# A change to a kernel

A Trainium2 kernel in raw Bass. Each change is traced through the code before it is run; then its result is given, and at the end why.

## The inputs

The reference program's inputs, by name, type and shape:

~~~text
L0_attn_a_u: float32 [2, 512, 256]
L0_attn_a_W_in: float32 [1288, 256]
L0_attn_a_conv_w: float32 [768, 1, 4]
L0_attn_a_conv_b: float32 [768]
L0_attn_a_dt_bias: float32 [8]
L0_attn_a_A_log: float32 [8]
L0_attn_a_D: float32 [8]
L0_attn_a_norm_w: float32 [512]
L0_attn_a_W_out: float32 [256, 512]
L0_attn_b_Wq: float32 [256, 256]
L0_attn_b_bq: float32 [256]
L0_attn_b_Wk: float32 [256, 256]
L0_attn_b_bk: float32 [256]
L0_attn_b_Wv: float32 [256, 256]
L0_attn_b_bv: float32 [256]
L0_attn_b_Wo: float32 [256, 256]
L0_attn_b_bo: float32 [256]
L0_attn_b_pk: float32 [1, 4, 256]
L0_attn_b_pv: float32 [1, 4, 256]
L0_ffn_Wr: float32 [256, 8]
L0_ffn_br: float32 [8]
L0_ffn_W1: float32 [256, 1024]
L0_ffn_b1: float32 [1024]
L0_ffn_W2: float32 [1024, 256]
L0_ffn_b2: float32 [256]
L0_ffn_A1: float32 [8, 16, 256]
L0_ffn_B1: float32 [8, 1024, 16]
L0_ffn_A2: float32 [8, 16, 1024]
L0_ffn_B2: float32 [8, 256, 16]
~~~

## The kernel

This version passes the check below. Parts that the changes do not touch are left out, as marked.

~~~python
import math
from contextlib import ExitStack
import concourse.bass as bass
from concourse import mybir
P = 128
BATCH, SEQ, DM = 2, 512, 256
TPB = SEQ // P
NT = BATCH * TPB
KD = DM // P
EPS = 1e-5
DI, DS, NH, HD, DCONV = 512, 128, 8, 64, 4
CD = DI + 2 * DS
# ... lines 13 to 15 left out
AH, AD, PRE, TOPK = 16, 16, 4, 64
SLOT = 32
QT = AH * SLOT // P
KT = AH * AD // P
HPT = P // SLOT
# ... lines 21 to 27 stand in the diff
SHIFT = 2.0
DIAG = P + PRE
NE, RK, FF = 8, 16, 1024
# ... lines 31 to 43 left out
R_DTB, R_AL, R_D, R_BR, R_B2, R_BV, R_BO = 0, 8, 16, 24, 32, 288, 544
# ... lines 45 to 48 left out
    def sb(name, shape, dt=F32):
        return ctx.enter_context(nc.sbuf_tensor(name, shape, dt))
    T = Tiles()
    T.x = sb("x", [P, NT, DM])
    T.xn = sb("xn", [P, NT, DM])
    T.xnT = sb("xnT", [P, BATCH, KD, SEQ])
    T.ln_st = sb("ln_st", [P, NT, 6])
    T.ln_mv = sb("ln_mv", [P, NT, 2])
    T.ln_ve = sb("ln_ve", [P, NT])
    T.ln_r = sb("ln_r", [P, NT])
    T.cols = sb("cols", [P, NCOL])
    T.rows = sb("rows", [P, NROW])
    T.wq = sb("wq", [P, KD, AH * SLOT])
    T.wk = sb("wk", [P, KD, DM])
    T.wv = sb("wv", [P, KD, DM])
    T.wo = sb("wo", [P, KD, DM])
    T.pre_k = sb("pre_k", [P, KT, PRE])
    T.w_ra = sb("w_ra", [P, KD, NE + P])
    T.w1 = sb("w1", [P, KD, FF])
    T.b1l = sb("b1l", [P, FF])
    T.w2a = sb("w2a", [P, FT, DM + P])
    T.b2l = sb("b2l", [P, DM])
    T.ident = sb("ident", [P, P])
    T.ones = sb("ones", [P, P])
    T.upto = sb("upto", [P, P])
    T.after = sb("after", [P, P])
    T.half = sb("half", [P, NT])
    T.iota16 = sb("iota16", [P, DEPTH])
    T.iota8 = T.iota16[:, 0:NE]
    T.minus1 = sb("minus1", [P, GH])
    T.blocks = sb("blocks", [P, P])
    T.tab = sb("tab", [P, TPB, 4])
    T.ident_b = sb("ident_b", [P, P], BF16)
    T.mask_b = sb("mask_b", [P, DIAG], BF16)
    T.ps = ctx.enter_context(nc.psum_tensor("ps", [P, 8, 512], F32))
    return T
def start_up(nc, T, d):
    with ExitStack() as ctx:
# ... lines 87 to 110 left out
        with nc.Block() as block:
            @block.sync
            def _(sp):
                for dst, src in loads:
                    sp.dma_start(dst, src).then_inc(s_load, 16)
                for dst, src in later_loads:
                    sp.dma_start(dst, src).then_inc(T.s_later, 16)
                sp.wait_ge(s_load, 16 * len(loads))
            @block.gpsimd
            def _(pool):
# ... lines 121 to 161 left out
        def sem(name):
            return ctx.enter_context(nc.semaphore(f"{tag}_{name}"))
        self.T = T
# ... lines 165 to 172 left out
        T, lo, hi = self.T, b * TPB, (b + 1) * TPB
# ... lines 174 to 185 left out
        T, lo, hi = self.T, b * TPB, (b + 1) * TPB
# ... lines 187 to 189 left out
        T = self.T
# ... lines 191 to 197 left out
        T = self.T
# ... lines 199 to 202 left out
        def sb(name, shape, dt=F32):
            return ctx.enter_context(nc.sbuf_tensor("m_" + name, shape, dt))
        def sem(name):
            return ctx.enter_context(nc.semaphore("m_" + name))
        ps = T.ps
# ... lines 208 to 212 left out
        v, rl, na, u, s1, s2, s3, s4, dts, a, dw, _ = [sm[:, i, :] for i in range(12)]
# ... lines 214 to 257 left out
        s_y = sem("y")
# ... lines 259 to 448 left out
            def link(ins):
                done[0] += 1
                ins.then_inc(s_dve, 1)
                dve.wait_ge(s_dve, done[0])
# ... lines 453 to 549 left out
def ffn(nc, T, tag, out=None):
    with ExitStack() as ctx:
        def sb(name, shape, dt=F32):
            return ctx.enter_context(nc.sbuf_tensor(f"{tag}_{name}", shape, dt))
        def sem(name):
            return ctx.enter_context(nc.semaphore(f"{tag}_{name}"))
        ps = T.ps
        lg = sb("lg", [P, NT, NE])
        top = sb("top", [P, NT, NE])
        idx = sb("idx", [P, NT, NE], U32)
        idf = sb("idf", [P, NT, NE])
        neg = sb("neg", [P, NT])
# ... lines 562 to 583 left out
        s_neg = sem("neg")
# ... lines 585 to 588 left out
        s_h0 = sem("h0")
# ... lines 590 to 593 left out
        s_wide = sem("wide")
        s_wTp = sem("wTp")
        s_wT = sem("wT")
        s_rank = sem("rank")
# ... lines 598 to 603 left out
        RT, HB, DN, TP, RK_ACC = (0, 1, 2, 3), (6, 7, 2, 3), (6, 7), 4, (0, 1)
# ... lines 605 to 731 left out
        def _(dve):
            done = [0]
            def link(ins):
                done[0] += 1
                ins.then_inc(s_dve, 1)
                dve.wait_ge(s_dve, done[0])
            def route(b):
                own = slice(b * TPB, (b + 1) * TPB)
# ... lines 740 to 766 left out
            for b in range(BATCH):
# ... lines 768 to 793 left out
                for f in range(FT):
# ... lines 795 to 802 left out
                    dve.tensor_tensor(mixT[:, f, :], part[:, i % 2, 0, :], part[:, i % 2, 1, :],
                                      ALU.add).then_inc(s_mix, 1)
                dve.wait_ge(s_rank, 2 * (b + 1))
# ... lines 806 to 810 left out
                dve.tensor_tensor(t2T[:, :], part[:, 0, 0, :], part[:, 0, 1, :], ALU.add).then_inc(s_t2T, 1)
                dve.wait_ge(s_t2T, b + 1)
                for t in range(TPB):
# ... lines 814 to 817 left out
                    dve.tensor_tensor(T.x[:, g, :], ps[:, DN[t % 2], 0:DM], xa[:, t, :], ALU.add).then_inc(s_x, 1)
            dve.wait_ge(s_x, NT)
        @block.sync
        def _(sp):
            if out is not None:
                for g in range(NT):
                    b, t = divmod(g, TPB)
                    sp.wait_ge(s_x, g + 1)
                    sp.dma_start(out[b, t * P:(t + 1) * P, :], T.x[:, g, :]).then_inc(s_out, 16)
                sp.wait_ge(s_out, 16 * NT)
def attention(nc, T):
    with ExitStack() as ctx:
        def sb(name, shape, dt=F32):
            return ctx.enter_context(nc.sbuf_tensor("a_" + name, shape, dt))
        def sem(name):
            return ctx.enter_context(nc.semaphore("a_" + name))
        ps = T.ps
        WMAX = SEQ + PRE
        ROUNDS = TOPK // 8
        VW = SLOT
# ... lines 838 to 845 stand in the diff
        mom1 = sb("mom1", [P, TPB, AH])
        mom2 = sb("mom2", [P, TPB, AH])
        sd = sb("sd", [P, TPB, AH])
        tmp = sb("tmp", [P, TPB, AH])
        shift = sb("shift", [P, TPB, AH])
        thr0 = sb("thr0", [P, TPB, AH])
        gain = sb("gain", [P, TPB, AH])
        y = sb("y", [P, YR, GH, WMAX])
# ... lines 854 to 862 stand in the diff
        c2 = sb("c2", [P, 2, GH])
        w = sb("w", [P, 8, GH])
        off0 = sb("off0", [P, 2, GH])
        move = sb("move", [P, 2, GH])
        thr1 = sb("thr1", [P, 2, GH])
        thr2 = sb("thr2", [P, 2, GH])
        below = sb("below", [P, GH, WMAX])
        m16 = sb("m16", [P, 2, GH, DEPTH])
# ... lines 871 to 873 left out
        thr = sb("thr", [P, 2, 2, GH])
        bad = sb("bad", [P, 2, GH + 1])
# ... lines 876 to 883 stand in the diff
        o = sb("o", [P, TPB, DM])
        oT = qT[:, :, 0:DM].rearrange("p t (k c) -> p t k c", k=KD)
        xa = qT[:, :, DM:2 * DM]
# ... lines 887 to 889 left out
        s_qkT = sem("qkT")
        s_v = sem("v")
        s_vs = sem("vs")
        s_one = sem("one")
# ... lines 894 to 902 left out
        s_sd = sem("sd")
# ... lines 904 to 910 stand in the diff
        s_thr1 = sem("thr1")
        s_thr2 = sem("thr2")
# ... lines 913 to 924 stand in the diff
        s_vt = sem("vt")
        s_pv = sem("pv")
# ... lines 927 to 933 left out
        s_gen = sem("gen")
        s_ht = sem("ht")
        s_low = sem("low")
        block = ctx.enter_context(nc.Block())
        QB, VB = (2, 3, 4, 5), (6, 7)
        KTB, GB, QTB, QGB = (2, 3), (4, 5), (2, 3), ((6, 7), (0, 1))
        SC, TB, HT, OB = (2, 4), (6, 7), 1, 0
        FB, FO = (2, 3, 4, 5), (6, 7)
        GPT = AH // GH
# ... lines 943 to 953 stand in the diff
            return (place_of(g)[1] + 1) * P + PRE
        def banks(g, u):
            if width(g) <= SEQ:
# ... lines 957 to 963 stand in the diff
        def _(pe):
            def project(b):
# ... lines 966 to 968 left out
                for i in range(KT + QT):
                    wt, m = (T.wk, i) if i < KT else (T.wq, i - KT)
                    if i >= 4:
                        pe.wait_ge(s_qkT, b * (KT + QT) + i - 3)
# ... lines 973 to 976 left out
                for t in range(TPB):
                    if t >= 2:
                        pe.wait_ge(s_vs, b * TPB + t - 1)
# ... lines 980 to 983 left out
                pe.wait_ge(s_qkT, (b + 1) * (KT + QT))
            def moments(b):
# ... lines 986 to 1002 left out
                pe.wait_ge(s_vs, (b + 1) * TPB)
                for t in range(TPB):
# ... lines 1005 to 1014 left out
                    for m in range(QT):
                        q = qT[:, m, t * P:(t + 1) * P]
                        pe.matmul(ps[:, QGB[t % 2][0], m * P:(m + 1) * P], q, gram[:, m % KT, :], start=True, stop=True)
                        last = pe.matmul(ps[:, QGB[t % 2][1], m * HPT:(m + 1) * HPT], q, k_sum[:, m % KT, :],
# ... lines 1019 to 1070 stand in the diff
                if g:
                    pe.wait_ge(s_on, g)
                pe.transpose(ps[:, OB, 0:P], ohT[:, :], T.ident[:, :]).then_inc(s_back, 1)
            def turn_tokens(n):
                t = n % TPB
                pe.wait_ge(s_on, (n // TPB + 1) * GPB)
# ... lines 1077 to 1088 left out
            for b in range(BATCH):
                project(b)
# ... lines 1091 to 1111 stand in the diff
                    finish(n)
                pe.wait_ge(s_x, (b + 1) * TPB)
        @block.scalar
        def _(act):
            act.activation(bqs[:, :], T.cols[:, C_BQ:C_BQ + QT], ACT.Copy, scale=AD ** -0.5).then_inc(s_bqs, 1)
            act.wait_ge(s_bqs, 1)
            def project(b):
                norm.scalar(act, b)
                for i in range(KT + QT):
                    m = i if i < KT else i - KT
                    act.wait_ge(s_qk, b * (KT + QT) + i + 1)
                    if i >= KT:
                        ins = act.activation(qT[:, m, :], ps[:, QB[i % 4], :], ACT.Identity, bias=bqs[:, m:m + 1],
                                             scale=AD ** -0.5)
                    else:
# ... lines 1127 to 1135 stand in the diff
                for t in range(TPB):
                    act.wait_ge(s_qt, b * TPB + t + 1)
                    if t >= 2:
                        act.wait_ge(s_mom, b * TPB + t - 1)
                    act.activation(q_tok[:, t % 2, :], ps[:, QTB[t % 2], :], ACT.Copy).then_inc(s_qtok, 1)
                act.wait_ge(s_var, b + 1)
                act.activation(tmp[:, :, :], sd[:, :, :], ACT.Sqrt).then_inc(s_sd, 1)
            def count(g, n, bias, out, done, used):
                if g >= 2:
                    act.wait_ge(used, g - 1)
                if g:
                    act.wait_ge(done, g * GH)
                for u in range(GH):
# ... lines 1149 to 1174 stand in the diff
                    act.wait_ge(s_back, g)
                act.activation(ohT[:, :], ps[:, HT, 0:P], ACT.Copy).then_inc(s_ohT, 1)
            def turn_out(n):
                act.wait_ge(s_oTp, n + 1)
                act.activation(oT[:, n % TPB, :, :], ps[:, FB[n % TPB], 0:DM].rearrange("p (k t) -> p k t", k=KD),
# ... lines 1180 to 1203 stand in the diff
        def _(pool):
            done = [0]
            def link(ins):
                done[0] += 1
# ... lines 1208 to 1217 stand in the diff
                    pool.wait_ge(s_y, b * GPB * GH)
                    pool.wait_ge(s_c0, b * GPB * GH)
                link(pool.tensor_tensor(tmp[:, :, :], mom1[:, :, :], mom1[:, :, :], ALU.mult))
                link(pool.tensor_tensor(sd[:, :, :], mom2[:, :, :], tmp[:, :, :], ALU.subtract))
                pool.tensor_scalar(sd[:, :, :], sd[:, :, :], 1e-20, None, ALU.max).then_inc(s_var, 1)
                pool.wait_ge(s_sd, b + 1)
                pool.tensor_scalar(thr0[:, :, :], tmp[:, :, :], SHIFT, None, ALU.mult)
                pool.tensor_tensor(gain[:, :, :], tmp[:, :, :], T.tab[:, :, 1:2].to_broadcast([P, TPB, AH]), ALU.mult)
                link(pool.tensor_tensor(sd[:, :, :], tmp[:, :, :], T.tab[:, :, 0:1].to_broadcast([P, TPB, AH]),
# ... lines 1227 to 1239 stand in the diff
                off1, diff, square, far, rise, least, over, step = (w[:, i, :] for i in range(8))
                link(pool.tensor_scalar(off1, c1[:, q, :], float(2 * AIM - width(g)), None, ALU.add))
                pool.tensor_tensor(diff, off1, off0[:, q, :], ALU.subtract)
# ... lines 1243 to 1250 left out
                link(pool.tensor_tensor(step, step, over, ALU.mult))
                if g >= 2:
# ... lines 1253 to 1258 stand in the diff
                if t * P + 1 + PRE <= TOPK:
                    pool.tensor_scalar(thr[:, q, 0, :], thr[:, q, 0, :], T.tab[:, t, 2:3], T.tab[:, t, 3:4], ALU.mult,
# ... lines 1261 to 1286 stand in the diff
            def signal(ins):
                done[0] += 1
                ins.then_inc(s_dve, 1)
            def link(ins):
                signal(ins)
                dve.wait_ge(s_dve, done[0])
            def moments(b):
# ... lines 1294 to 1301 left out
                for t in range(TPB):
# ... lines 1303 to 1309 left out
                    link(dve.scalar_tensor_tensor(prod[:, :], ps[:, QGB[t % 2][0], :], 1.0 / SEQ, q_tok[:, t % 2, :],
                                                  ALU.mult, ALU.mult))
# ... lines 1312 to 1350 stand in the diff
                if stage == 0:
                    dve.wait_ge(s_m16, (g + 1) * GH)
                    dve.wait_ge(s_c2, (g + 1) * GH)
                    ins = dve.tensor_tensor(place[:, :, :], rank[:, t, :].unsqueeze(1).to_broadcast(shape),
                                            c2[:, q, :].unsqueeze(2).to_broadcast(shape), ALU.is_equal)
                    signal(ins)
                dve.wait_ge(s_dve, done[0])
                if stage == 1:
                    for n in range(2):
                        ins = dve.tensor_tensor(picked[:, n, :, :], place[:, :, :], m16[:, q, :, n:n + DEPTH - 1],
                                                ALU.mult)
# ... lines 1362 to 1368 stand in the diff
                    dve.scalar_tensor_tensor(bad[:, q, 0:GH], thr[:, q, 1, :], 0.0, thr[:, q, 0, :], ALU.max, ALU.is_ge,
                                             accum_out=bad[:, q, GH:GH + 1]).then_inc(s_rank, 1)
            def general(g, u):
                wd = width(g)
                yu = y[:, g % YR, u, 0:wd]
                dve.max(m8[:, 0, :], yu).then_inc(s_gen, 1)
                n = 1
                for r in range(ROUNDS):
                    dve.wait_ge(s_gen, n)
                    dve.match_replace(left[:, 0:wd], m8[:, r, :], yu if r == 0 else left[:, 0:wd],
                                      SENT).then_inc(s_gen, 1)
                    n += 1
                    dve.wait_ge(s_gen, n)
# ... lines 1382 to 1419 stand in the diff
                dve.tensor_tensor(T.x[:, n, :], ps[:, FO[n % 2], 0:DM], xa[:, n % TPB, :], ALU.add).then_inc(s_x, 1)
# ... lines 1421 to 1474 stand in the diff
        T = place(nc, ctx)
        T.s_later = ctx.enter_context(nc.semaphore("s_later"))
        with nc.sbuf_tensor("w_in", [P, KD, IN_PROJ], F32) as w_in, nc.sbuf_tensor("w_out", [P, ET, DM], F32) as w_out:
# ... lines 1478 to 1482 left out
        attention(nc, T)
# ... lines 1484 to 1494 stand in the diff
        lo, hi = -8.0, 8.0
        for _ in range(60):
            mid = 0.5 * (lo + hi)
            if 0.5 * (1.0 + math.erf(mid / math.sqrt(2.0))) < share:
                lo = mid
# ... lines 1500 to 1521 left out
        for odd in range(2):
# ... lines 1523 to 1557 left out
~~~

## The check

Each version is built for the chip and then run in the instruction-level simulator with its race detector on. The run must end, and the outputs must be finite and agree with the reference within bounds. A version can fail by a data race, a semaphore race, a deadlock, NaN or inf, wrong values, a read of memory that it has not written, or a refusal by the build. The simulator fills memory that was never written with NaN and refuses most reads of bytes that still belong to an earlier tile. The race detector takes semaphore waits and drains, with what follows from them, as order. Queue order serves between TensorE's matmuls and transposes, except in the row-tile case below; on another engine it does not order a compute instruction's write after an earlier compute instruction's read, whatever the distance. It also counts as data races, when nothing orders them, two engines on one PSUM bank and 32-partition quadrant, reads included; two matmuls from different row tiles of one tiling mode into one bank and quadrant; and two Pool instructions in which different Q7 cores both read or both write the same 16 partitions, the cores being counted from each operand's start partition. A wait on an engine's compute instruction covers its earlier compute instructions. Most reads of SBUF or PSUM bytes last written under another tensor's name are refused, padding included.

## Change 1, to the kernel above

~~~diff
--- before.py
+++ after.py
@@ -21,7 +21,7 @@
 SENT = -3.0e38
 NEG = -1.0e30
 GH = 4
-YR, ER, NR = 5, 3, 4
+YR, ER = 5, 4
 DEPTH = 16
 AIM = TOPK - DEPTH // 2
 FAR = (DEPTH - 1.5) ** 2
@@ -838,8 +838,8 @@
         TAIL = GH * PRE
         qT = sb("qT", [P, QT, SEQ])
         kT = sb("kT", [P, KT, WMAX])
-        v = sb("v", [P, TPB, AH, VW])
-        v_tail = sb("v_tail", [TAIL, TPB, AH, VW])
+        v = sb("v", [P, TPB, KT, 2, HPT, VW])
+        v_tail = sb("v_tail", [TAIL, TPB, KT, 2, HPT, VW])
         bqs = sb("bqs", [P, QT])
         gram = sb("gram", [P, KT, P])
         k_sum = sb("k_sum", [P, KT, HPT])
@@ -854,9 +854,13 @@
         k_tok = y[:, 0, :, 0:DM]
         q_tok = y[:, 1, 0:2, 0:SEQ]
         prod = y[:, 1, 2, 0:SEQ]
-        E = sb("E", [P, ER, GH, WMAX])
+        mb = sb("mb", [P, 2, GH, WMAX], BF16)
         ymax = sb("ymax", [P, YR, GH])
-        nmax = sb("nmax", [P, NR, GH])
+        nh = sb("nh", [P, 2, GH], BF16)
+        nl = sb("nl", [P, 2, GH, PRE], BF16)
+        mt = sb("mt", [P, 2, GH, PRE], BF16)
+        nmax = sb("nmax", [P, 2, GH])
+        k_end = sb("k_end", [P, KT, TPB, GH, PRE])
         junk = sb("junk", [P, 3, GH, WMAX], BF16)
         c0 = sb("c0", [P, 2, GH])
         c1 = sb("c1", [P, 2, GH])
@@ -876,8 +880,7 @@
         flags = sb("flags", [P, 2, GH + 1])
         left = sb("left", [P, WMAX])
         m8 = sb("m8", [P, ROUNDS, 8])
-        prT = sb("prT", [P, 2, SEQ])
-        tail = sb("tail", [P, 2, TAIL])
+        prT = sb("prT", [P, ER, SEQ])
         tailT = sb("tailT", [TAIL, P])
         ohT = sb("ohT", [P, P])
         rinv = sb("rinv", [P, 2, GH])
@@ -904,7 +907,7 @@
         s_thr0 = sem("thr0")
         s_sc = sem("sc")
         s_y = sem("y")
-        s_nmax = sem("nmax")
+        s_neg = sem("neg")
         s_c0 = sem("c0")
         s_c1 = sem("c1")
         s_c2 = sem("c2")
@@ -913,12 +916,12 @@
         s_m16 = sem("m16")
         s_rank = sem("rank")
         s_flag = sem("flag")
-        s_E = sem("E")
-        s_sel = sem("sel")
-        s_tp = sem("tp")
+        s_mb = sem("mb")
+        s_mt = sem("mt")
+        s_st = sem("st")
+        s_kend = sem("kend")
         s_pT = sem("pT")
-        s_tail = sem("tail")
-        s_tt = sem("tt")
+        s_tl = sem("tl")
         s_tailT = sem("tailT")
         s_ohT = sem("ohT")
         s_back = sem("back")
@@ -943,11 +946,15 @@
         GPB = TPB * GPT
         LAG = 4
         def place_of(g):
-            half, j = divmod(g % GPB, GPB // 2)
-            return g // GPB, ((1, 2), (3, 0))[half][j % 2], j // 2 * GH
-        def tile_of(h):
-            odd, half, slot = h % 2, h // 2 // HPT, h // 2 % HPT
-            return odd * KT + half, half, SLOT * slot
+            sizes, j = divmod(g % GPB, GPB // 2)
+            odd, half = divmod(j // 2, KT)
+            return g // GPB, ((1, 2), (3, 0))[sizes][j % 2], odd, half
+        def own_heads(ap, g):
+            _, _, odd, half = place_of(g)
+            return ap.rearrange("p (half slot odd) -> p half slot odd", half=KT, odd=2)[:, half, :, odd]
+        def head_of(g, u):
+            _, _, odd, half = place_of(g)
+            return half * 2 * HPT + 2 * u + odd
         def by_head(ap):
             return ap.rearrange("p (half slot odd) -> p odd half slot", half=KT, odd=2)
         def width(g):
@@ -957,7 +964,7 @@
                 return ps[:, SC[0] + u, :]
             return ps[:, SC[u % 2]:SC[u % 2] + 2, :].rearrange("p a c -> p (a c)")
         def steps(b):
-            return range(b * GPB - 1, (b + 1) * GPB + LAG)
+            return range(b * GPB - 1, (b + 1) * GPB + LAG + 1)
         def mine(b, g):
             return b * GPB <= g < (b + 1) * GPB
         @block.tensor
@@ -1019,52 +1026,77 @@
                                          start=True, stop=True)
                     last.then_inc(s_qg, 1)
                 pe.wait_ge(s_mom, (b + 1) * TPB)
-                pe.wait_ge(s_one, 4)
+                pe.wait_ge(s_one, 5)
                 pe.wait_ge(s_vt, 16 * (b + 1) * (GH + 1))
-            def scores(g, u):
-                b, t, h0 = place_of(g)
-                h = h0 + u
-                if width(g) > SEQ and u >= 2:
-                    pe.wait_ge(s_y, g * GH + u - 1)
+                pe.wait_ge(s_kend, (b + 1) * 2 * HPT)
+            def scores(g, us):
+                b, t, odd, half = place_of(g)
+                mq, lo, top = odd * KT + half, t * P, min(width(g), SEQ)
+                if width(g) > SEQ and us[0] >= 2:
+                    pe.wait_ge(s_y, g * GH + us[0])
                 elif g:
                     pe.wait_ge(s_y, g * GH)
-                mq, m, r = tile_of(h)
-                q = qT[r:r + SLOT, mq, t * P:(t + 1) * P]
-                out = banks(g, u)
-                lo, top = t * P, min(width(g), SEQ)
-                pe.matmul(out[:, 0:top], q, kT[r:r + SLOT, m, 0:top], start=True, stop=False, skip_group_check=True)
-                last = pe.matmul(out[:, lo:top], T.ident_b[:, :], T.mask_b[:, 0:top - lo], start=False, stop=True,
-                                 skip_group_check=True)
-                if width(g) > SEQ:
-                    pe.matmul(out[:, SEQ:WMAX], q, kT[r:r + SLOT, m, SEQ:WMAX], start=True, stop=False,
-                              skip_group_check=True)
-                    last = pe.matmul(out[:, SEQ:WMAX], T.ident_b[:, :], T.mask_b[:, P:DIAG], start=False, stop=True,
-                                     skip_group_check=True)
-                last.then_inc(s_sc, 1)
-            def turn_tails(g):
-                pe.wait_ge(s_tail, g + 1)
+                for u in us:
+                    own = slice(u * SLOT, (u + 1) * SLOT)
+                    pe.matmul(banks(g, u)[:, 0:top], qT[own, mq, t * P:(t + 1) * P], kT[own, half, 0:top], start=True,
+                              stop=False, skip_group_check=True)
+                for u in us:
+                    own = slice(u * SLOT, (u + 1) * SLOT)
+                    if width(g) > SEQ:
+                        pe.matmul(banks(g, u)[:, SEQ:WMAX], qT[own, mq, t * P:(t + 1) * P], kT[own, half, SEQ:WMAX],
+                                  start=True, stop=False, skip_group_check=True)
+                for u in us:
+                    last = pe.matmul(banks(g, u)[:, lo:top], T.ident_b[:, :], T.mask_b[:, 0:top - lo], start=False,
+                                     stop=True, skip_group_check=True)
+                    if width(g) > SEQ:
+                        last = pe.matmul(banks(g, u)[:, SEQ:WMAX], T.ident_b[:, :], T.mask_b[:, P:DIAG], start=False,
+                                         stop=True, skip_group_check=True)
+                    last.then_inc(s_sc, 1)
+            def across_tail(g):
+                b, t, odd, half = place_of(g)
+                mq, q, out = odd * KT + half, g % 2, ps[0:TAIL, HT, P:2 * P]
+                pe.wait_ge(s_mt, g + 1)
+                pe.wait_ge(s_neg, g + 1)
                 if g:
                     pe.wait_ge(s_ohT, g)
-                pe.transpose(ps[0:TAIL, HT, P:2 * P], tail[:, g % 2, :], T.ident[:, :]).then_inc(s_tt, 1)
-            def turn(g, u):
-                t, i = place_of(g)[1], g * GH + u
+                pe.matmul(out, k_end[:, half, t, :, :].rearrange("p u c -> p (u c)"), qT[:, mq, t * P:(t + 1) * P],
+                          start=True, stop=False, skip_group_check=True)
+                pe.matmul(out, mt[:, q, :, :].rearrange("p u c -> p (u c)"), T.ident_b[:, :], start=False, stop=False,
+                          skip_group_check=True)
+                pe.matmul(out, nl[:, q, :, :].rearrange("p u c -> p (u c)"), T.ident_b[:, :], start=False, stop=True,
+                          skip_group_check=True).then_inc(s_tl, 1)
+            def across(g, us):
+                b, t, odd, half = place_of(g)
+                mq, q, wide = odd * KT + half, g % 2, (t + 1) * P
+                i = g * GH + us[0]
                 if i >= 2:
-                    pe.wait_ge(s_pT, i - 1)
+                    pe.wait_ge(s_pT, i)
                 for j in range(t + 1):
-                    last = pe.transpose(ps[:, TB[i % 2], j * P:(j + 1) * P], E[:, g % ER, u, j * P:(j + 1) * P],
-                                        T.ident[:, :])
-                last.then_inc(s_tp, 1)
-            def values(g, u):
-                b, t, h0 = place_of(g)
-                i = g * GH + u
-                pe.wait_ge(s_pT, i + 1)
+                    for u in us:
+                        own = slice(u * SLOT, (u + 1) * SLOT)
+                        pe.matmul(ps[:, TB[u % 2], j * P:(j + 1) * P], kT[own, half, j * P:(j + 1) * P],
+                                  qT[own, mq, t * P:(t + 1) * P], start=(j == 0), stop=False, skip_group_check=True)
+                for u in us:
+                    out = ps[:, TB[u % 2], 0:wide]
+                    for j in range(t + 1):
+                        pe.matmul(out[:, j * P:(j + 1) * P], mb[:, q, u, j * P:(j + 1) * P], T.ident_b[:, :],
+                                  start=False, stop=False, skip_group_check=True)
+                    every = T.ident_b[:, :].unsqueeze(1).to_broadcast([P, t + 1, P])
+                    pe.matmul(out, nh[:, q, u:u + 1].to_broadcast([P, P]), every, start=False, stop=False,
+                              skip_group_check=True)
+                    pe.matmul(out, nl[:, q, u, 0:1].to_broadcast([P, P]), every, start=False, stop=True,
+                              skip_group_check=True).then_inc(s_st, 1)
+            def values(g, us):
+                b, t, odd, half = place_of(g)
+                pe.wait_ge(s_pT, g * GH + us[-1] + 1)
                 for j in range(t + 1):
-                    last = pe.matmul(ps[u * SLOT:(u + 1) * SLOT, HT, 0:P], v[:, j, h0 + u, :],
-                                     prT[:, i % 2, j * P:(j + 1) * P], start=(j == 0), stop=False,
-                                     skip_group_check=True)
+                    for u in us:
+                        last = pe.matmul(ps[u * SLOT:(u + 1) * SLOT, HT, 0:P], v[:, j, half, odd, u, :],
+                                         prT[:, u, j * P:(j + 1) * P], start=(j == 0), stop=False,
+                                         skip_group_check=True)
                 last.then_inc(s_pv, 1)
-                if u == GH - 1:
-                    pe.matmul(ps[:, HT, 0:P], v_tail[:, t, h0:h0 + GH, :].rearrange("p h c -> p (h c)"), tailT[:, :],
+                if us[-1] == GH - 1:
+                    pe.matmul(ps[:, HT, 0:P], v_tail[:, t, half, odd, :, :].rearrange("p u c -> p (u c)"), tailT[:, :],
                               start=False, stop=True, skip_group_check=True).then_inc(s_ht, 1)
             def turn_back(g):
                 pe.wait_ge(s_ohT, g + 1)
@@ -1091,21 +1123,19 @@
                 moments(b)
                 for k in steps(b):
                     first = (GH if width(k + 1) <= SEQ else 2) if mine(b, k + 1) else 0
-                    for u in range(first):
-                        scores(k + 1, u)
+                    if first:
+                        scores(k + 1, range(first))
+                    if mine(b, k - LAG - 1):
+                        turn_back(k - LAG - 1)
                     if mine(b, k - LAG):
-                        g = k - LAG
-                        turn_tails(g)
-                        turn(g, 0)
-                        for u in range(GH):
-                            if u + 1 < GH:
-                                turn(g, u + 1)
-                            values(g, u)
-                    if mine(b, k + 1):
-                        for u in range(first, GH):
-                            scores(k + 1, u)
+                        across_tail(k - LAG)
+                        across(k - LAG, (0, 1))
+                    if first == 2:
+                        scores(k + 1, (2, 3))
                     if mine(b, k - LAG):
-                        turn_back(k - LAG)
+                        across(k - LAG, (2, 3))
+                        values(k - LAG, (0, 1))
+                        values(k - LAG, (2, 3))
                 for n in range(b * TPB, (b + 1) * TPB):
                     turn_tokens(n)
                 for n in range(b * TPB, (b + 1) * TPB):
@@ -1127,9 +1157,19 @@
                         ins = act.activation(kT[:, m, 0:SEQ], ps[:, QB[i % 4], :], ACT.Identity,
                                              bias=T.cols[:, C_BK + m:C_BK + m + 1])
                     ins.then_inc(s_qkT, 1)
+            def key_ends(b):
+                act.wait_ge(s_one, 5)
+                act.wait_ge(s_qkT, b * (KT + QT) + KT)
+                if b:
+                    act.wait_ge(s_ht, b * GPB)
+                for u in range(HPT):
+                    own = slice(u * SLOT, (u + 1) * SLOT)
+                    act.activation(k_end[own, :, 0:TPB - 1, u, :], kT[own, :, P:SEQ].rearrange(
+                        "p m (t c) -> p m t c", c=P)[:, :, :, 0:PRE], ACT.Copy).then_inc(s_kend, 1)
+                    act.activation(k_end[own, :, TPB - 1, u, :], kT[own, :, SEQ:WMAX], ACT.Copy).then_inc(s_kend, 1)
             def moments(b):
                 if b:
-                    act.wait_ge(s_sel, b * GPB * GH)
+                    act.wait_ge(s_mb, b * GPB * GH)
                 for j in range(TPB):
                     act.wait_ge(s_kt, b * TPB + j + 1)
                     act.activation(k_tok[:, j, :], ps[:, KTB[j % 2], 0:DM], ACT.Copy).then_inc(s_ktok, 1)
@@ -1149,26 +1189,20 @@
                     if done is s_c0:
                         act.wait_ge(s_y, g * GH + u + 1)
                     act.activation(junk[:, n, u, 0:width(g)], y[:, g % YR, u, 0:width(g)], ACT.Sign,
-                                   bias=bias[:, u:u + 1], scale=-1.0,
+                                   bias=bias(u), scale=-1.0,
                                    accum_out=out[:, g % 2, u:u + 1]).then_inc(done, 1)
             def exponents(g):
-                act.wait_ge(s_nmax, g + 1)
-                if g >= ER:
-                    act.wait_ge(s_tp, (g - ER + 1) * GH)
+                t = place_of(g)[1]
+                act.wait_ge(s_tl, g + 1)
+                if g:
+                    act.wait_ge(s_ht, g)
+                act.activation(tailT[:, :], ps[0:TAIL, HT, P:2 * P], ACT.Exp).then_inc(s_tailT, 1)
                 for u in range(GH):
-                    act.activation(E[:, g % ER, u, 0:width(g)], y[:, g % YR, u, 0:width(g)], ACT.Exp,
-                                   bias=nmax[:, g % NR, u:u + 1]).then_inc(s_E, 1)
-            def turn(g):
-                t = place_of(g)[1]
-                act.wait_ge(s_tt, g + 1)
-                act.activation(tailT[:, :], ps[0:TAIL, HT, P:2 * P], ACT.Copy).then_inc(s_tailT, 1)
-                for u in range(GH):
-                    i = g * GH + u
-                    act.wait_ge(s_tp, i + 1)
-                    if i >= 2:
-                        act.wait_ge(s_pv, i - 1)
-                    act.activation(prT[:, i % 2, 0:(t + 1) * P], ps[:, TB[i % 2], 0:(t + 1) * P],
-                                   ACT.Copy).then_inc(s_pT, 1)
+                    act.wait_ge(s_st, g * GH + u + 1)
+                    if g:
+                        act.wait_ge(s_pv, 2 * (g - 1) + 1 + u // 2)
+                    act.activation(prT[:, u, 0:(t + 1) * P], ps[:, TB[u % 2], 0:(t + 1) * P],
+                                   ACT.Exp).then_inc(s_pT, 1)
             def take_heads(g):
                 act.wait_ge(s_ht, g + 1)
                 if g:
@@ -1180,24 +1214,23 @@
                                ACT.Copy).then_inc(s_oT, 1)
             for b in range(BATCH):
                 project(b)
+                key_ends(b)
                 moments(b)
                 act.wait_ge(s_thr0, b + 1)
                 for k in steps(b):
+                    if mine(b, k - LAG - 1):
+                        take_heads(k - LAG - 1)
+                    if mine(b, k - 1):
+                        act.wait_ge(s_thr1, k)
+                        count(k - 1, 1, lambda u: thr1[:, (k - 1) % 2, u:u + 1], c1, s_c1, s_thr2)
+                    if mine(b, k):
+                        t = place_of(k)[1]
+                        count(k, 0, lambda u: thr0[:, t, head_of(k, u):head_of(k, u) + 1], c0, s_c0, s_thr1)
+                    if mine(b, k - LAG):
+                        exponents(k - LAG)
                     if mine(b, k - 2):
                         act.wait_ge(s_thr2, k - 1)
-                        count(k - 2, 2, thr2[:, k % 2, :], c2, s_c2, s_rank)
-                    if mine(b, k):
-                        _, t, h0 = place_of(k)
-                        count(k, 0, thr0[:, t, h0:h0 + GH], c0, s_c0, s_thr1)
-                    if mine(b, k - 1):
-                        act.wait_ge(s_thr1, k)
-                        count(k - 1, 1, thr1[:, (k - 1) % 2, :], c1, s_c1, s_thr2)
-                    if mine(b, k - 2):
-                        exponents(k - 2)
-                    if mine(b, k - LAG):
-                        turn(k - LAG)
-                    if mine(b, k - LAG):
-                        take_heads(k - LAG)
+                        count(k - 2, 2, lambda u: thr2[:, k % 2, u:u + 1], c2, s_c2, s_rank)
                 for n in range(b * TPB, (b + 1) * TPB):
                     turn_out(n)
         @block.gpsimd
@@ -1208,10 +1241,11 @@
                 ins.then_inc(s_pool, 1)
                 pool.wait_ge(s_pool, done[0])
             pool.tensor_copy(kT[:, :, SEQ:WMAX], T.pre_k[:, :, :]).then_inc(s_one, 1)
-            pool.memset(v[:, :, :, AD:AD + 1], 1.0).then_inc(s_one, 1)
-            pool.memset(v[:, :, :, AD + 1:VW], 0.0).then_inc(s_one, 1)
-            pool.memset(v_tail[:, :, :, :], 0.0).then_inc(s_one, 1)
-            pool.wait_ge(s_one, 4)
+            pool.memset(v[:, :, :, :, :, AD:AD + 1], 1.0).then_inc(s_one, 1)
+            pool.memset(v[:, :, :, :, :, AD + 1:VW], 0.0).then_inc(s_one, 1)
+            pool.memset(v_tail[:, :, :, :, :, :], 0.0).then_inc(s_one, 1)
+            pool.memset(k_end[:, :, :, :, :], 0.0).then_inc(s_one, 1)
+            pool.wait_ge(s_one, 5)
             def first_thresholds(b):
                 pool.wait_ge(s_mom, (b + 1) * TPB)
                 if b:
@@ -1227,13 +1261,12 @@
                                         ALU.mult))
                 pool.tensor_tensor(shift[:, :, :], sd[:, :, :], mom1[:, :, :], ALU.subtract).then_inc(s_thr0, 1)
             def newton(g):
-                _, t, h0 = place_of(g)
-                q = g % 2
-                t0 = thr0[:, t, h0:h0 + GH]
+                t, q = place_of(g)[1], g % 2
+                t0 = own_heads(thr0[:, t, :], g)
                 if g >= 2:
                     pool.wait_ge(s_c1, (g - 1) * GH)
                 link(pool.tensor_scalar(off0[:, q, :], c0[:, q, :], float(2 * AIM - width(g)), None, ALU.add))
-                link(pool.tensor_tensor(move[:, q, :], off0[:, q, :], gain[:, t, h0:h0 + GH], ALU.mult))
+                link(pool.tensor_tensor(move[:, q, :], off0[:, q, :], own_heads(gain[:, t, :], g), ALU.mult))
                 pool.tensor_tensor(thr1[:, q, :], t0, move[:, q, :], ALU.add).then_inc(s_thr1, 1)
             def secant(g):
                 q = g % 2
@@ -1253,6 +1286,18 @@
                     pool.wait_ge(s_c2, (g - 1) * GH)
                     pool.wait_ge(s_m16, (g - 1) * GH)
                 pool.tensor_tensor(thr2[:, q, :], thr1[:, q, :], step, ALU.subtract).then_inc(s_thr2, 1)
+            def negate(g):
+                q = g % 2
+                if g >= 2:
+                    pool.wait_ge(s_st, (g - 1) * GH)
+                    pool.wait_ge(s_tl, g - 1)
+                pool.wait_ge(s_y, (g + 1) * GH)
+                link(pool.tensor_scalar(nmax[:, q, :], ymax[:, g % YR, :], -1.0, None, ALU.mult))
+                link(pool.tensor_tensor(nmax[:, q, :], nmax[:, q, :], own_heads(shift[:, place_of(g)[1], :], g),
+                                        ALU.add))
+                link(pool.tensor_copy(nh[:, q, :], nmax[:, q, :]))
+                pool.tensor_tensor(nl[:, q, :, :], nmax[:, q, :].unsqueeze(2).to_broadcast([P, GH, PRE]),
+                                   nh[:, q, :].unsqueeze(2).to_broadcast([P, GH, PRE]), ALU.subtract).then_inc(s_neg, 1)
             def spread_flags(g):
                 t, q = place_of(g)[1], g % 2
                 pool.wait_ge(s_rank, g + 1)
@@ -1261,26 +1306,22 @@
                                        ALU.add)
                     link(pool.tensor_scalar(bad[:, q, :], bad[:, q, :], T.tab[:, t, 2:3], None, ALU.mult))
                 if g >= 2:
-                    pool.wait_ge(s_sel, (g - 1) * GH)
+                    pool.wait_ge(s_mb, (g - 1) * GH)
                 pool.partition_all_reduce(flags[:, q, :], bad[:, q, :], P, RADD).then_inc(s_flag, 1)
             for b in range(BATCH):
                 norm.gpsimd(pool, b)
             for b in range(BATCH):
                 first_thresholds(b)
                 for k in steps(b):
-                    if mine(b, k):
-                        pool.wait_ge(s_y, (k + 1) * GH)
-                        if k >= NR:
-                            pool.wait_ge(s_E, (k - NR + 1) * GH)
-                        pool.tensor_scalar(nmax[:, k % NR, :], ymax[:, k % YR, :], -1.0, None,
-                                           ALU.mult).then_inc(s_nmax, 1)
-                        pool.wait_ge(s_c0, (k + 1) * GH)
-                        newton(k)
                     if mine(b, k - 1):
                         pool.wait_ge(s_c1, k * GH)
                         secant(k - 1)
-                    if mine(b, k - 2):
-                        spread_flags(k - 2)
+                    if mine(b, k):
+                        pool.wait_ge(s_c0, (k + 1) * GH)
+                        newton(k)
+                    if mine(b, k - 3):
+                        negate(k - 3)
+                        spread_flags(k - 3)
         @block.vector
         def _(dve):
             done = [0]
@@ -1312,39 +1353,39 @@
                     squares = prod[:, :].rearrange("p (odd half slot c) -> p odd half slot c", odd=2, half=KT, slot=HPT)
                     dve.tensor_reduce(by_head(mom2[:, t, :]), squares, AX_X, ALU.add).then_inc(s_mom, 1)
             def take_scores(g, u):
-                b, t, h0 = place_of(g)
+                b, t, odd, half = place_of(g)
+                h = head_of(g, u)
                 dve.wait_ge(s_thr0, b + 1)
                 if g >= YR and u == 0:
-                    dve.wait_ge(s_E, (g - YR + 1) * GH)
                     dve.wait_ge(s_c2, (g - YR + 1) * GH)
-                    dve.wait_ge(s_nmax, g - YR + 1)
-                    dve.wait_ge(s_sel, (g - YR + 1) * GH)
+                    dve.wait_ge(s_neg, g - YR + 1)
+                    dve.wait_ge(s_mb, (g - YR + 1) * GH)
                 i = g * GH + u
                 dve.wait_ge(s_sc, i + 1)
                 dve.tensor_scalar(y[:, g % YR, u, 0:width(g)], banks(g, u)[:, 0:width(g)],
-                                  shift[:, t, h0 + u:h0 + u + 1], None, ALU.add, ALU.max,
+                                  shift[:, t, h:h + 1], None, ALU.add, ALU.max,
                                   accum_out=ymax[:, g % YR, u:u + 1]).then_inc(s_y, 1)
-            def largest_below(g):
+            def largest_below(g, stage):
                 q = g % 2
-                dve.wait_ge(s_thr2, g + 1)
-                if g >= 2:
-                    dve.wait_ge(s_rank, g - 1)
-                if g:
-                    dve.wait_ge(s_m16, g * GH)
-                for stage in range(4):
-                    for u in range(GH):
-                        yu, z = y[:, g % YR, u, 0:width(g)], below[:, u, 0:width(g)]
-                        if stage:
-                            dve.wait_ge(s_low, (g * 3 + stage - 1) * GH + u + 1)
-                        if stage == 0:
-                            dve.scalar_tensor_tensor(z, yu, thr2[:, q, u:u + 1], yu, ALU.is_lt,
-                                                     ALU.mult).then_inc(s_low, 1)
-                        elif stage == 1:
-                            dve.max(m16[:, q, u, 0:8], z).then_inc(s_low, 1)
-                        elif stage == 2:
-                            dve.match_replace(z, m16[:, q, u, 0:8], z, SENT).then_inc(s_low, 1)
-                        else:
-                            dve.max(m16[:, q, u, 8:16], z).then_inc(s_m16, 1)
+                if stage == 0:
+                    dve.wait_ge(s_thr2, g + 1)
+                    if g >= 2:
+                        dve.wait_ge(s_rank, g - 1)
+                    if g:
+                        dve.wait_ge(s_m16, g * GH)
+                for u in range(GH):
+                    yu, z = y[:, g % YR, u, 0:width(g)], below[:, u, 0:width(g)]
+                    if stage:
+                        dve.wait_ge(s_low, (g * 3 + stage - 1) * GH + u + 1)
+                    if stage == 0:
+                        dve.scalar_tensor_tensor(z, yu, thr2[:, q, u:u + 1], yu, ALU.is_lt,
+                                                 ALU.mult).then_inc(s_low, 1)
+                    elif stage == 1:
+                        dve.max(m16[:, q, u, 0:8], z).then_inc(s_low, 1)
+                    elif stage == 2:
+                        dve.match_replace(z, m16[:, q, u, 0:8], z, SENT).then_inc(s_low, 1)
+                    else:
+                        dve.max(m16[:, q, u, 8:16], z).then_inc(s_m16, 1)
             def find_rank(g, stage):
                 t, q = place_of(g)[1], g % 2
                 shape = [P, GH, DEPTH - 1]
@@ -1362,7 +1403,7 @@
                     signal(ins)
                 elif stage == 2:
                     if g >= 2:
-                        dve.wait_ge(s_sel, (g - 1) * GH)
+                        dve.wait_ge(s_mb, (g - 1) * GH)
                         dve.wait_ge(s_flag, g - 1)
                     signal(dve.tensor_reduce(thr[:, q, :, :], picked[:, :, :, :], AX_X, ALU.add))
                 elif stage == 3:
@@ -1382,38 +1423,40 @@
                     if r + 1 < ROUNDS:
                         dve.max(m8[:, r + 1, :], left[:, 0:wd]).then_inc(s_gen, 1)
                         n += 1
-                dve.scalar_tensor_tensor(E[:, g % ER, u, 0:wd], left[:, 0:wd], SENT, E[:, g % ER, u, 0:wd],
-                                         ALU.is_equal, ALU.mult).then_inc(s_gen, 1)
+                dve.tensor_scalar(left[:, 0:wd], left[:, 0:wd], SENT, NEG, ALU.not_equal, ALU.mult).then_inc(s_gen, 1)
                 dve.wait_ge(s_gen, n + 1)
+                dve.tensor_tensor(yu, yu, left[:, 0:wd], ALU.add).then_inc(s_gen, 1)
+                dve.wait_ge(s_gen, n + 2)
                 dve.sem_clear(s_gen)
-            def probabilities(g):
+            def choose(g):
                 q, wd = g % 2, width(g)
                 dve.wait_ge(s_flag, g + 1)
-                dve.wait_ge(s_E, (g + 1) * GH)
+                if g >= 2:
+                    dve.wait_ge(s_st, (g - 1) * GH)
+                    dve.wait_ge(s_tl, g - 1)
                 any_head = dve.value_load(flags[0:1, q, GH:GH + 1].bitcast(I32))
                 with dve.If(any_head > 0):
                     for u in range(GH):
                         bad_head = dve.value_load(flags[0:1, q, u:u + 1].bitcast(I32))
                         with dve.If(bad_head > 0):
                             general(g, u)
-                            dve.memset(thr[:, q, 0, u:u + 1], SENT)
+                            dve.memset(thr[:, q, 0, u:u + 1], 0.1 * NEG)
                             dve.drain()
                 for u in range(GH):
-                    dve.scalar_tensor_tensor(E[:, g % ER, u, 0:wd], y[:, g % YR, u, 0:wd], thr[:, q, 0, u:u + 1],
-                                             E[:, g % ER, u, 0:wd], ALU.is_ge, ALU.mult).then_inc(s_sel, 1)
-            def take_tail(g):
+                    dve.tensor_scalar(mb[:, q, u, 0:wd], y[:, g % YR, u, 0:wd], thr[:, q, 0, u:u + 1], NEG, ALU.is_lt,
+                                      ALU.mult).then_inc(s_mb, 1)
+                dve.wait_ge(s_mb, (g + 1) * GH)
+                dve.wait_ge(s_neg, g + 1)
                 t = place_of(g)[1]
-                dve.wait_ge(s_sel, (g + 1) * GH)
-                if g >= 2:
-                    dve.wait_ge(s_tt, g - 1)
-                dve.tensor_copy(tail[:, g % 2, :].rearrange("p (h c) -> p h c", h=GH),
-                                E[:, g % ER, :, (t + 1) * P:(t + 1) * P + PRE]).then_inc(s_tail, 1)
+                dve.tensor_tensor(mt[:, q, :, :], mb[:, q, :, (t + 1) * P:(t + 1) * P + PRE],
+                                  nh[:, q, :].unsqueeze(2).to_broadcast([P, GH, PRE]), ALU.add).then_inc(s_mt, 1)
             def normalise(g):
-                _, t, h0 = place_of(g)
+                _, t, odd, half = place_of(g)
                 dve.wait_ge(s_back, g + 1)
                 ov = ps[:, OB, 0:P].rearrange("p (h d) -> p h d", h=GH)
                 link(dve.reciprocal(rinv[:, g % 2, :], ov[:, :, AD]))
-                dve.tensor_tensor(o[:, t, h0 * AD:(h0 + GH) * AD].rearrange("p (h d) -> p h d", h=GH), ov[:, :, 0:AD],
+                mine_o = o[:, t, :].rearrange("p (half slot odd d) -> p half slot odd d", half=KT, odd=2, d=AD)
+                dve.tensor_tensor(mine_o[:, half, :, odd, :], ov[:, :, 0:AD],
                                   rinv[:, g % 2, :].unsqueeze(2).to_broadcast([P, GH, AD]), ALU.mult).then_inc(s_on, 1)
             def residual(n):
                 dve.wait_ge(s_f, n + 1)
@@ -1421,54 +1464,56 @@
             for b in range(BATCH):
                 if b == 0:
                     norm.vector(dve, 0)
-                dve.wait_ge(s_one, 4)
+                dve.wait_ge(s_one, 5)
                 for t in range(TPB if b == 0 else 0):
                     link(dve.tensor_scalar(rank[:, t, :], T.iota16[:, 0:DEPTH - 1], 2.0,
                                            float((t + 1) * P + PRE - 2 * (TOPK - 1)), ALU.mult, ALU.add))
                 for t in range(TPB):
                     dve.wait_ge(s_v, b * TPB + t + 1)
-                    dve.tensor_tensor(v[:, t, :, 0:AD], ps[:, VB[t % 2], 0:DM].rearrange("p (h d) -> p h d", h=AH),
-                                      T.rows[:, R_BV:R_BV + DM].rearrange("p (h d) -> p h d", h=AH),
-                                      ALU.add).then_inc(s_vs, 1)
+                    for half in range(KT):
+                        cols = slice(half * P, (half + 1) * P)
+                        ins = dve.tensor_tensor(
+                            v[:, t, half, :, :, 0:AD].rearrange("p odd slot d -> p slot odd d"),
+                            ps[:, VB[t % 2], cols].rearrange("p (slot odd d) -> p slot odd d", slot=HPT, odd=2),
+                            T.rows[:, R_BV + half * P:R_BV + (half + 1) * P].rearrange(
+                                "p (slot odd d) -> p slot odd d", slot=HPT, odd=2), ALU.add)
+                    ins.then_inc(s_vs, 1)
                 if b + 1 < BATCH:
                     norm.vector(dve, b + 1)
                 moments(b)
                 for k in steps(b):
+                    if mine(b, k - LAG):
+                        choose(k - LAG)
+                    for u in range(GH):
+                        if u == 2 and mine(b, k - 2):
+                            for stage in range(3):
+                                largest_below(k - 2, stage)
+                        if mine(b, k + 1):
+                            take_scores(k + 1, u)
+                        if mine(b, k - 3):
+                            find_rank(k - 3, u)
                     if mine(b, k - 2):
-                        largest_below(k - 2)
-                    if mine(b, k + 1):
-                        take_scores(k + 1, 0)
-                        take_scores(k + 1, 1)
+                        largest_below(k - 2, 3)
                     if mine(b, k - LAG - 1):
                         normalise(k - LAG - 1)
-                    if mine(b, k - 3):
-                        probabilities(k - 3)
-                    for stage in range(4):
-                        if mine(b, k - 2):
-                            find_rank(k - 2, stage)
-                        if mine(b, k + 1) and stage in (1, 2):
-                            take_scores(k + 1, stage + 1)
-                    if mine(b, k - 3):
-                        take_tail(k - 3)
                 dve.wait_ge(s_sc, (b + 1) * GPB * GH)
                 for t in range(TPB):
                     ins = dve.tensor_tensor(xa[:, t, :], T.x[:, b * TPB + t, :], T.rows[:, R_BO:R_BO + DM], ALU.add)
                 link(ins)
-                normalise((b + 1) * GPB - 1)
                 for n in range(b * TPB, (b + 1) * TPB):
                     residual(n)
             dve.wait_ge(s_x, NT)
         @block.sync
         def _(sp):
-            sp.wait_ge(s_one, 4)
+            sp.wait_ge(s_one, 5)
             for b in range(BATCH):
                 if b:
                     sp.wait_ge(s_ht, b * GPB)
                 sp.wait_ge(s_vs, (b + 1) * TPB)
                 for u in range(GH):
                     rows = slice(u * PRE, (u + 1) * PRE)
-                    sp.dma_start(v_tail[rows, 0:TPB - 1, u:AH:GH, :], v[0:PRE, 1:TPB, u:AH:GH, :]).then_inc(s_vt, 16)
-                sp.dma_start(v_tail[:, TPB - 1, :, :], T.pre_v).then_inc(s_vt, 16)
+                    sp.dma_start(v_tail[rows, 0:TPB - 1, :, :, u, :], v[0:PRE, 1:TPB, :, :, u, :]).then_inc(s_vt, 16)
+                sp.dma_start(v_tail[:, TPB - 1, :, :, :, :], T.pre_v).then_inc(s_vt, 16)
             sp.wait_ge(s_vt, 16 * BATCH * (GH + 1))
 def hybrid_layer(nc, d, out):
     with ExitStack() as ctx:
@@ -1484,11 +1529,11 @@
         ffn(nc, T, "f2", out)
 def prefix_values(pv):
     import numpy as np
-    p = np.zeros((GH, PRE, AH // GH, GH, SLOT), pv.dtype)
+    p = np.zeros((GH, PRE, KT, 2, HPT, SLOT), pv.dtype)
     for u in range(GH):
-        p[u, :, :, u, :AD] = pv.reshape(PRE, AH // GH, GH, AD)[:, :, u]
-        p[u, :, :, u, AD] = 1
-    return p.reshape(GH * PRE, AH, SLOT)
+        p[u, :, :, :, u, :AD] = pv.reshape(PRE, KT, HPT, 2, AD)[:, :, u]
+        p[u, :, :, :, u, AD] = 1
+    return p.reshape(GH * PRE, KT, 2, HPT, SLOT)
 def threshold_table():
     import numpy as np
     def quantile(share):
~~~

### Trace

1. Hunks in order.
- Constants: `ER` 3→4, `NR` gone.
- Buffers: `v` and `v_tail` become `[.., TPB, KT, 2, HPT, VW]`. `E` and `tail` go. `mb`, `nh`, `nl`, `mt`, `k_end` arrive, `nmax` has two slots, `prT` four.
- Semaphores: `s_neg`, `s_mb`, `s_mt`, `s_st`, `s_kend`, `s_tl` replace `s_nmax`, `s_E`, `s_sel`, `s_tp`, `s_tail`, `s_tt`.
- `place_of` regroups heads by (odd, half); `steps` is one longer.
- PE: `scores` in row-tile pairs; `across_tail` and `across` build transposed scores in banks 1, 6, 7; `values` in pairs.
- ACT: `key_ends`, Exp straight from PSUM, new order.
- Pool: `k_end` memset, `negate`, secant before newton, flags one step later.
- DVE: `choose` writes an additive mask; `largest_below` is split; `normalise` is regrouped.
- SP and `prefix_values`: new layout.

2. Head mapping. g=0: sizes 0, j=0, t=1, odd=0, half=0, heads 0,2,4,6. g=6: j=6, t=1, odd=1, half=1, heads 9,11,13,15. g=15: sizes 1, j=7, t=0, odd=1, half=1. `head_of` is `half*8 + 2u + odd`, and `own_heads` gives the same four with stride 2. `prefix_values` reshapes to (PRE, KT, HPT, 2, AD) and indexes slot u, leaving (PRE, KT, 2, AD), which matches its target. `normalise` writes `mine_o[:, half, :, odd, :]`, the same order.

3. Algebra. y is score + shift. `negate` forms -ymax + shift. `across` adds k·q, mask, `nh` and `nl`, so Exp sees y - ymax when selected and about -1e30 otherwise. `mt` holds mask + `nh`; `nl` is added separately. `k_end` is block diagonal over slots, so its (u c) rows match `v_tail` rows u*4+c. Zero blocks come from the Pool memset; ACT overwrites the diagonal after `act.wait_ge(s_one, 5)`. Increments are 2*4=8 per batch, and PE waits `(b + 1) * 2 * HPT`: 8, then 16.

4. Is causality lost, since `across` has no mask_b matmul? A future key has y near -1e30 and is masked if that is below thr. In the general path thr is 0.1*NEG, and unselected values gain NEG; selected future keys also stay near -1e30, below -1e29. For short rows of t=0, thr takes `T.tab[:, t, 3:4]`, whose value is on lines left out. It must lie between -1e30 and real scores; the printed lines do not decide this.

5. PSUM bits and row tiles. `across(g,(0,1))`: slot 0 goes to bank 6 and slot 1 to bank 7, each with start only at j=0; later columns find clear bits and overwrite, then the full-height matmuls add. `(2,3)` comes from row tiles 2 and 3 into banks 6 and 7. Can that meet tiles 0 and 1? `pe.wait_ge(s_pT, i)` with i=4g+2 requires both earlier Exps. The next g waits 4(g+1). Wide scores use banks 2-3 and 4-5, and the second pair waits `s_y` at 4g+2. Narrow scores use four separate banks.

6. Bank 1. `across_tail(g)` starts in quadrant 0 and would clear the bits of head sums, but g-1 has been read: it waits `s_ohT` g. `values` starts quadrant 0 only after `s_pT` 4g+2, behind the tail Exp on ACT. Columns for slots 1-3 start in their own quadrants. The final `v_tail` matmul needs `tailT`, covered by `s_pT` 4g+4.

7. Reuse of `prT` and `tailT`. For g=1, u=0 waits `s_pv` 1 and u=2 waits 2; `values` gives two per group. For g=31 the waits are 61 and 62. `tailT` waits `s_ht` g.

8. y ring. At k=4 `choose(0)` precedes `take_scores(5,0)`, which waits `s_c2` 4, `s_neg` 1, `s_mb` 4. Slot 0 is free. ymax is read by `negate(0)` at Pool step 3. For batch 1, ACT writes `k_tok` after `s_mb` 64, and `s_mb` follows flag, rank and `s_c2`, so ACT's own reads are finished too.

9. Mask and bias slots. `choose(2)` waits `s_st` 4 and `s_tl` 1, so PE finished with group 0. `negate(2)` waits the same; DVE's read of `nh` for group 0 precedes `s_mt`, on which `s_tl` depends. nmax, nh and nl are linked. shift is last read by the first pair of links before batch 1 rewrites it. `find_rank(g)` stage 2 rewrites thr after `s_mb` 4(g-1).

10. Deadlock, middle step k=8. PE: scores(9), turn_back(3), tail(4), across(4). turn_back(3) needs `s_ohT` 4 from ACT step 8's first act, fed by values(3) at PE step 7. Tail(4) needs choose(4), first on DVE step 8, needing flag 5 and neg 5 from Pool step 7. Pool step 7 needs `s_c1` 28 and `s_c0` 32, both on ACT step 7 before its exponents. negate(4) needs across(2), PE step 6. find_rank(5) needs c2 24, at ACT step 7's end, which needs exponents(3), PE and DVE step 7. With g=9 (t=0) scores are narrow. For wide g=8 at k=7, scores (2,3) wait `s_y` 34, given by DVE before its u==2 work; `take_scores(8,2)` then follows. No cycle closes.

11. Last trips. The range ends at k=20 for b=0: k-LAG-1=15, so turn_back(15), take_heads(15) and normalise(15) all run. The removed trailing `normalise` is replaced by this one.

12. xa aliases qT columns, and `across` now reads qT later than scores. `dve.wait_ge(s_sc, ...)` alone would be too weak. However, normalise(15) before it waited `s_back` 16, and that transpose follows every across on PE. The `k_end` rewrite waits `s_ht` 16.

13. General path: n is the count after the last match_replace; the waits n+1 and n+2 fit the two added increments before `sem_clear`.

14. Operands. bf16 stationary with bf16 identity; the bf16 moving block is at most 512 columns; `nh` broadcasts with step 0. The V adds have three free dims. `pool.memset(v[:, :, :, :, :, AD:AD+1], 1.0)` has five free dims that fold uniformly (stride 32). The SBUF page describes 4-D operand patterns; whether the builder folds is unseen. The DMA views fold to two free dims. SBUF shrinks: E's 24768 bytes go, mb adds 8256 and prT 4096.

15. Weighing. No race, cycle or miscount was found. Residual risks are the unseen threshold table (wrong values) and the folding of high-rank views (refusal). The riskiest new access is the late qT read against xa, closed by `dve.wait_ge(s_back, g + 1)` in `normalise`. The forecast is a pass.

Verdict before the run: it passes the check (chance of passing: 76 in 100).

### Result

The version passed the check. It also gave the right result on a Trainium2 chip.

## Why change 1 passed

A near version failed with a data race:

~~~text
RaceCondition: Single-core race (core 0)
READ(a_nmax) without proper synchronization with prior op WRITE(a_nmax) which is Pool instruction #137, but this READ is only synchronized with Pool instructions through #136.
Prior Instruction I-6005 :  PL TensorTensor wait:S[a_pool]>=30 out=[dt.float32@a_nmax_set:[[8, 128], [1, 4]]] in=[dt.float32@a_nmax_set:[[8, 128], [1, 4]], dt.float32@a_shift_set+16:[[64, 128], [2, 4]]] op=AluOpType.add 
Current Instruction I-6006 :  PL TensorCopy out=[dt.bfloat16@a_nh_set:[[8, 128], [1, 4]]] in=[dt.float32@a_nmax_set:[[8, 128], [1, 4]]]  update:S[a_pool]++1
~~~

From that version to this one:

~~~diff
--- before.py
+++ after.py
@@ -1294,5 +1294,6 @@
                 pool.wait_ge(s_y, (g + 1) * GH)
                 link(pool.tensor_scalar(nmax[:, q, :], ymax[:, g % YR, :], -1.0, None, ALU.mult))
-                pool.tensor_tensor(nmax[:, q, :], nmax[:, q, :], own_heads(shift[:, place_of(g)[1], :], g), ALU.add)
+                link(pool.tensor_tensor(nmax[:, q, :], nmax[:, q, :], own_heads(shift[:, place_of(g)[1], :], g),
+                                        ALU.add))
                 link(pool.tensor_copy(nh[:, q, :], nmax[:, q, :]))
                 pool.tensor_tensor(nl[:, q, :, :], nmax[:, q, :].unsqueeze(2).to_broadcast([P, GH, PRE]),
~~~

The break that the near version shows is in `negate`, where each Pool instruction after the first reads what the previous one wrote. The second rewrites `nmax[:, q, :]`; `pool.tensor_copy(nh[:, q, :], nmax[:, q, :])` reads it at once. What keeps this right is `link(pool.tensor_tensor(nmax[:, q, :], nmax[:, q, :], own_heads(...)`, because `link` adds an increment of `s_pool` and a `pool.wait_ge`.

The near version lacks that `link`. In its message I-6005 writes `a_nmax` and carries no update. I-6006, the TensorCopy into `a_nh`, reads it while synchronized only through #136, and the write is #137. The only differing lines are this wrapper.

The rule comes from the message: the checker does not take Pool queue order as order for a read after a write. The GPSIMD page warns of stale reads when a different core wrote the partitions. Here both operands start at the same partition, so harm from the near version on a chip is not shown (not run).

The following `link` on the copy orders `nh` and, with it, `nmax` before the subtraction into `nl`. That last write increments `s_neg`, which PE and DVE await. Two groups later, `pool.wait_ge(s_st, (g - 1) * GH)` and `pool.wait_ge(s_tl, g - 1)` guard slot reuse against PE's reads.

The trace in hindsight. The forecast was right, and steps 5 to 12 carry it. The near version's hazard was met only in step 9's phrase "nmax, nh and nl are linked". That is false for `nl`: three instructions go through `link` (two writing `nmax`, one writing `nh`), and the fourth, writing `nl`, has `.then_inc(s_neg, 1)`. Step 15 named qT against xa as riskiest, and the trace never set out the chain inside `negate`.

Step 1, "`scores` in row-tile pairs", holds only for wide groups; narrow ones pass all four slots through `range(first)`, as step 5 implies.

Step 4 rested on left-out table lines and step 14 on unseen folding. The pass settles both for these inputs and this build. It does not show whether the branch through `general` ran.

To carry over. When a change adds a chain of dependent Pool instructions, check each read of just-written bytes for a semaphore wait that covers that write (on the write itself or on a later Pool compute instruction) or a drain, link by link, even when both operands start at the same partition.
